# A change to a kernel

A Trainium2 kernel in raw Bass. Each change is traced through the code before it is run; then its result is given, and at the end why.

## The inputs

The reference program's inputs, by name, type and shape:

~~~text
x: float32 [32, 64, 256]
ctx_1024: float32 [32, 1601, 256]
mask_BxSxS2_ik1: int32 [32, 64, 1601]
L0_xattn_Wq: float32 [256, 256]
L0_xattn_bq: float32 [256]
L0_xattn_Wk: float32 [256, 256]
L0_xattn_bk: float32 [256]
L0_xattn_Wv: float32 [256, 256]
L0_xattn_bv: float32 [256]
L0_attn_Wq: float32 [256, 256]
L0_attn_bq: float32 [256]
L0_attn_Wk: float32 [256, 256]
L0_attn_bk: float32 [256]
L0_attn_Wv: float32 [256, 256]
L0_attn_bv: float32 [256]
L0_attn_Wo: float32 [256, 256]
L0_attn_bo: float32 [256]
L0_attn_dp_w1: float32 [256, 128]
L0_attn_dp_b1: float32 [128]
L0_attn_ln_g: float32 [128]
L0_attn_ln_b: float32 [128]
L0_attn_dp_w2: float32 [128, 1]
L0_attn_dp_b2: float32 [1]
L0_attn_g_w1: float32 [1, 16]
L0_attn_g_b1: float32 [16]
L0_attn_g_w2: float32 [16, 1]
L0_attn_g_b2: float32 [1]
L0_ffn_wqkv: float32 [24, 256]
L0_ffn_w1: float32 [8, 1408, 256]
L0_ffn_w2: float32 [8, 256, 704]
~~~

## The kernel

This version passes the check below. Parts that the changes do not touch are left out, as marked.

~~~python
from contextlib import ExitStack
import numpy as np
import concourse.bass as bass
from concourse import mybir
F32 = mybir.dt.float32
BF16 = mybir.dt.bfloat16
F16 = mybir.dt.float16
I32 = mybir.dt.int32
U32 = mybir.dt.uint32
ALU = mybir.AluOpType
ACT = mybir.ActivationFunctionType
AX = mybir.AxisListType
P = 128
B, S, D = 32, 64, 256
NK = 1601
H, DH = 16, 16
E, F, TOP = 8, 704, 2
DC = D // P
TOK = B * S
TILES = TOK // P
KT = -(-NK // P)
# ... lines 22 to 25 left out
OUT = [2 * PW * p for p in range(PAIRS)]
WHOLE = PAIRS - 1
LIFT = 6.0
VW = DH + 1
# ... lines 30 to 41 left out
CH = 512
NCH = TOK // CH
NEWTON = 15
UH = H // 2
CT = CH // P
AUGR = 64 + 3 * H
KPROJ = DC * KC
STRIP = 2 * DH
STACK = 3 * STRIP
ST = 256
NT = (TOP * TOK + E * (ST - 1)) // ST
NH = NT * ST // P
NR = TOP * TILES * E
UN = FT // 2
# ... lines 56 to 62 stand in the diff
VU = -(-KT // 2)
MUNITS = 2 * PAIRS
# ... lines 65 to 78 left out
    for at, (kind, n, banks) in enumerate(uses):
# ... lines 80 to 94 left out
def program(nc, a, out):
    with ExitStack() as ctx:
        def sb(name, shape, dt=F32):
            return ctx.enter_context(nc.sbuf_tensor(name, shape, dt))
        def sem(name):
            return ctx.enter_context(nc.semaphore(name))
        score = ctx.enter_context(nc.psum_tensor("score", [P, 4, 512], F32))
# ... lines 102 to 122 left out
            def step(ins):
                ins.then_inc(s_newton, 1)
                chain[0] = chain[0] + 1
                dve.wait_ge(s_newton, chain[0])
# ... lines 127 to 135 left out
        with ExitStack() as c1:
# ... lines 137 to 217 left out
            def strip(r, c):
                at = STRIP * ((r + c % 2) % 4)
                return slice(at, at + STRIP)
            with nc.Block() as block:
                @block.sync
                def _(sp):
                    sp.dma_start(x_all[:], a["x"].rearrange("(t p) d -> p t d", p=P)).then_inc(x_in, 16)
                    for dst, src in CONSTS:
                        sp.dma_start(dst, src).then_inc(consts_in, 16)
# ... lines 227 to 236 left out
                    def stack_queries(b, j):
                        sp.wait_ge(qb_ready, 2 * b + 2)
                        for r in range(4):
                            for z, src in enumerate((qh, ql, qh)):
                                sp.dma_start(qst[STRIP * z:STRIP * z + STRIP, j].rearrange("p (t r) q -> p t r q", t=DC)[:, :, r],
                                             src[STRIP * r:STRIP * r + STRIP, j].rearrange("p t a q -> p t (a q)")).then_inc(qst_in[j], 16)
# ... lines 243 to 247 left out
                    def stack_keys(b, part):
                        sp.wait_ge(k_kept, KPROJ * b + (KPROJ // 2 if part == 0 else KPROJ))
                        after(sp, st_done, KT * b + (KSPLIT + 1 - KT if part == 0 else 0))
                        for r in range(4):
                            for z, src in enumerate((kh, kh, kl)):
                                for c in (2 * part, 2 * part + 1):
                                    cols = slice(KW * c, min(KW * c + KW, NK))
                                    sp.dma_start(kst[STRIP * z:STRIP * z + STRIP].rearrange("p (t r) k -> p t r k", t=DC)[:, :, r, cols],
                                                 src[strip(r, c), :, cols]).then_inc(stacked[part], 16)
# ... lines 257 to 272 left out
                def _(pool):
                    def add(i):
# ... lines 275 to 316 left out
                def _(dve):
# ... lines 318 to 351 left out
                    def keep_vh(b, j, u):
                        n = KROWS[2 * u]
                        tiles = min(2, KT - 2 * u)
# ... lines 355 to 358 left out
                    def keep_vl(b, j, u):
                        n = KROWS[2 * u]
                        tiles = min(2, KT - 2 * u)
# ... lines 362 to 370 left out
                    def normalize(b, i, j):
                        dve.wait_ge(pv_done, b * KT + KT)
                        if j == 0:
                            after(dve, att_done, i)
                        rows = slice(S * j, S * j + S)
                        for jj in range(2):
                            q = slice(S * jj, S * jj + S)
                            two = o_acc[q, 0:OUT[WHOLE]].rearrange("q (p z w) -> q p z w", z=2, w=PW)
                            one = o_acc[q, OUT[WHOLE]:OUT[WHOLE] + PW]
                            head = slice(DH * jj, DH * jj + DH)
                            dve.tensor_copy(ohigh[q, 0:WHOLE], two[:, :, 0, head]).then_inc(rs_done, 1)
                            dve.tensor_copy(osum[rows, WHOLE, jj], one[:, head]).then_inc(osum_done, 1)
                            dve.reciprocal(rs[rows, 0:WHOLE, jj], two[:, :, 0, 2 * DH]).then_inc(osum_done, 1)
                            dve.reciprocal(rs[rows, WHOLE:PAIRS, jj], one[:, 2 * DH:PW]).then_inc(osum_done, 1)
                        dve.wait_ge(rs_done, b * 2 + 2)
                        for jj in range(2):
                            q = slice(S * jj, S * jj + S)
                            two = o_acc[q, 0:OUT[WHOLE]].rearrange("q (p z w) -> q p z w", z=2, w=PW)
                            dve.tensor_tensor(osum[rows, 0:WHOLE, jj], ohigh[q, 0:WHOLE], two[:, :, 1, DH * jj:DH * jj + DH], ALU.add).then_inc(osum_done, 1)
                    def maxima(b, j, n):
# ... lines 391 to 393 left out
                        dve.tensor_tensor_reduce(junk[:, n % 2], ring[:, 0:2, 0:KW],
                                                 mbias[:, 2 * KW * half:2 * KW * half + 2 * KW].rearrange("p (c k) -> p c k", c=2),
                                                 1.0, -3e38, ALU.add, ALU.max, mx[:, p, half:half + 1]).then_inc(m_read, 1)
                    def shift(b):
                        dve.wait_ge(m_read, b * MUNITS + MUNITS)
                        after(dve, mt_done, b)
                        dve.tensor_reduce(m8[:], mx[:], AX.X, ALU.max).then_inc(m8_done, 1)
                    def spread_shift(b):
                        dve.wait_ge(mt_done, b + 1)
                        rows = slice(64, 64 + PAIRS)
                        dve.scalar_tensor_tensor(qaug[rows], mt_ps.unsqueeze(1).to_broadcast([PAIRS, PAIRS, P]), MOST,
                                                 sel_m[rows].unsqueeze(2).to_broadcast([PAIRS, PAIRS, P]),
                                                 ALU.min, ALU.mult).then_inc(qaug_ready, 1)
                    def prepare_mask(b, i, j):
# ... lines 408 to 410 left out
                        dve.tensor_scalar(mbias[:, 0:NK], msk[:], 1, -BIG, ALU.is_equal, ALU.mult).then_inc(mask_ready, 1)
# ... lines 412 to 430 left out
                    dve.wait_ge(q_kept, DC * NCH)
# ... lines 432 to 435 left out
                def _(act):
# ... lines 437 to 451 left out
                    for n in range(NCH):
                        for t in range(n * (CH // P), (n + 1) * (CH // P)):
                            at = P * t - CH * n
# ... lines 455 to 485 left out
                def _(pe):
# ... lines 487 to 566 left out
                    def values(b, j, kt):
# ... lines 568 to 572 left out
                        for p in range(PAIRS):
                            high, low = ph[0:n, u, p, :], pl[0:n, u, p, :]
                            at, vv, last = OUT[p], v[0:n, j, kt, p], kt == KT - 1
# ... lines 576 to 587 left out
                    def period(b, i, j, do_a, do_b):
                        nb, ni, nj = b + 1, i + j, 1 - j
                        for kind, n in PE_ORDER:
# ... lines 591 to 594 left out
                            elif kind == "K" and do_b:
                                project_k(nb, nj, n)
                            elif kind == "M" and do_b:
                                max_scores(nb, ni, nj, n)
                            elif kind == "V" and do_b:
                                project_v(nb, nj, n)
                            elif kind == "T" and do_b:
# ... lines 602 to 605 left out
                    pe.wait_ge(q_kept, DC * NCH)
                    periods(pe, period)
        with ExitStack() as c2:
            def sb2(name, shape, dt=F32):
# ... lines 610 to 615 stand in the diff
                wq2, wk2, wo2 = (sb3(n, [P, DC, D]) for n in ("wq2", "wk2", "wo2"))
                wvd = sb3("wvd", [P, DC, D + DP])
# ... lines 618 to 644 left out
                CONSTS2 = [(wq2[:], a["aWq"]), (wk2[:], a["aWk"]), (bq2[:], a["abq"]), (bk2[:], a["abk"])]
                CONSTS3 = [(wvd[:, :, 0:D], a["aWv"]), (wvd[:, :, D:D + DP], a["dp_w1"])]
# ... lines 647 to 653 stand in the diff
                N_CONSTS2, N_CONSTS3 = 16 * len(CONSTS2), 16 * len(CONSTS3)
                consts2_in, consts3_in = sem("consts2_in"), sem("consts3_in")
# ... lines 656 to 671 left out
                bo_added, ao_turned, aoT_ready, wo_done, x3_ready = (
                    sem(n) for n in ("bo_added", "ao_turned", "aoT_ready", "wo_done", "x3_ready"))
                r_done, mixed_kept = sem("router_done"), sem("mixed_kept")
# ... lines 675 to 681 stand in the diff
                    return [t - lag] if 0 <= t - lag < TILES else []
                def late(t, lag):
# ... lines 684 to 690 stand in the diff
                with nc.Block() as block:
                    @block.sync
                    def _(sp):
                        for dst, src in CONSTS2:
                            sp.dma_start(dst, src).then_inc(consts2_in, 16)
                        for dst, src in CONSTS3:
                            sp.dma_start(dst, src).then_inc(consts3_in, 16)
# ... lines 698 to 717 left out
                        for n in range(NCH):
                            part = slice(CH * n, CH * n + CH)
                            sp.wait_ge(x3_ready, CT * n + CT)
# ... lines 721 to 726 left out
                    def _(pool):
                        def low_weights(n):
                            k = n % PIECES
                            pool.wait_ge(ws_high, n + 1)
                            pool.tensor_tensor(w_parts[k][:, 1], w_whole[k][:], w_parts[k][:, 0], ALU.subtract).then_inc(ws_low, 1)
                        def queries(t):
                            pool.wait_ge(q2_kept, DC * (t // CT) + DC)
                            after(pool, st2_done, 2 * (t - 1))
                            for z in range(2):
                                pool.tensor_tensor(qb[:, t % 2, z], q2[:, z, :, P * t:P * t + P].unsqueeze(2).to_broadcast([P, DC, 2, P]),
                                                   sel_p[:].unsqueeze(1).unsqueeze(3).to_broadcast([P, DC, 2, P]), ALU.mult).then_inc(qb_ready, 1)
# ... lines 738 to 741 left out
                        pool.tensor_tensor(x_all[:], x_all[:], bo2[:].unsqueeze(1).to_broadcast([P, TILES, D]), ALU.add).then_inc(bo_added, 1)
# ... lines 743 to 753 left out
                    def _(dve):
# ... lines 755 to 763 left out
                        def stats(t, z):
                            dve.bn_stats(ln_st[:, t, :], x_all[:, t, :]).then_inc(st3[z], 1)
# ... lines 766 to 771 left out
                        def normalize(t, z):
                            dve.tensor_scalar(ao[:, t, :], x_all[:, t, :], ln_mv[:, t, 0:1], ln_y[:, t:t + 1],
                                              ALU.subtract, ALU.mult).then_inc(xn3[z], 1)
                        count = [0]
                        def step(ins):
                            ins.then_inc(d_step, 1)
                            count[0] += 1
                            dve.wait_ge(d_step, count[0])
                        def over_tiles(w, n):
                            return w[:].unsqueeze(1).to_broadcast([P, CT, n])
                        def gate_moments(n):
                            first, end = CT * n, CT * n + CT
                            dve.wait_ge(vd_kept, end)
                            for t in range(first, end):
                                dve.bn_stats(ln_st[:, t, :], hd[:, t]).then_inc(hd_st, 1)
                            dve.wait_ge(hd_st, end)
                            for t in range(first, end):
                                dve.bn_aggr(ln_mv[:, t, :], ln_st[:, t, :]).then_inc(hd_mv, 1)
                            dve.wait_ge(hd_mv, end)
                            newton(first, CT)
                        def gate_hidden(n):
                            first, end = CT * n, CT * n + CT
                            for t in range(first, end):
                                dve.tensor_scalar(hd[:, t], hd[:, t], ln_mv[:, t, 0:1], ln_y[:, t:t + 1],
                                                  ALU.subtract, ALU.mult).then_inc(hd_norm, 1)
                            dve.wait_ge(hd_norm, end)
                            h = hd[:, first:end]
                            step(dve.tensor_tensor(h, h, over_tiles(lng, DP), ALU.mult))
                            dve.tensor_tensor(h, h, over_tiles(lnb, DP), ALU.add).then_inc(hd_ready, 1)
                        def gate_drift(n):
                            dve.wait_ge(hd_gelu, n + 1)
                            step(dve.tensor_tensor(hg[:], hg[:], over_tiles(w2d, DP), ALU.mult))
                            step(dve.tensor_reduce(drift[:, 0], hg[:], AX.X, ALU.add))
                            step(dve.tensor_scalar(drift[:, 1], drift[:, 0], b2d[:, 0:1], None, ALU.add))
                            step(dve.tensor_tensor(pre[:, 0], over_tiles(gw1, GW), drift[:, 1].unsqueeze(2).to_broadcast([P, CT, GW]), ALU.mult))
                            dve.tensor_tensor(pre[:, 0], pre[:, 0], over_tiles(gb1, GW), ALU.add).then_inc(pre_ready, 1)
                        def gate_sum(n):
                            dve.wait_ge(pre_gelu, n + 1)
                            step(dve.tensor_tensor(gin[:], pre[:, 1], over_tiles(gw2, GW), ALU.mult))
                            dve.tensor_reduce(gate[:, 0], gin[:], AX.X, ALU.add).then_inc(gin_ready, 1)
                        def gate_values(n):
                            dve.wait_ge(gate_ready, n + 1)
                            dve.wait_ge(clear_done, 4)
                            after(dve, pv2_done, CT * (n - 1))
                            for b in range(2):
                                rows = slice(64 * b, 64 * b + 64)
                                dve.tensor_tensor(v2[rows, n % 2, :, :, b, 0:DH], vb[rows, CT * n:CT * n + CT].rearrange("p t (h d) -> p t h d", h=H),
                                                  gate[rows, 1].unsqueeze(2).unsqueeze(3).to_broadcast([S, CT, H, DH]), ALU.mult).then_inc(v2_ready, 1)
# ... lines 820 to 830 left out
                        for n in range(NCH):
                            for m in range(DC):
                                cols = slice(CH * n, CH * n + CH)
                                for z, (high, kept, dst, bias) in enumerate(((q2h_kept, q2_kept, q2, bq2), (k2h_kept, k2_kept, k2, bk2))):
                                    dve.wait_ge(high, n * DC + m + 1)
                                    dve.scalar_tensor_tensor(dst[:, 1, m, cols], q_bank(z, m), bias[:, m:m + 1], dst[:, 0, m, cols],
                                                             ALU.add, ALU.subtract).then_inc(kept, 1)
# ... lines 838 to 842 left out
                            for t in range(CT * n, CT * n + CT):
                                dve.wait_ge(vd_done, t + 1)
                                dve.tensor_tensor(vb[:, t], out2[t % 2][:, 0:D], bv2[:], ALU.add)
                                dve.tensor_tensor(hd[:, t], out2[t % 2][:, D:D + DP], b1d[:], ALU.add).then_inc(vd_kept, 1)
# ... lines 847 to 850 left out
                        def maxima(t):
                            dve.wait_ge(s2_done, 2 * t + 2)
                            dve.tensor_reduce(m16[:], score[:, 0:2].rearrange("p r (h k) -> p (r h) k", k=S), AX.X, ALU.max).then_inc(m16_done, 1)
                        def spread(t):
# ... lines 855 to 857 left out
                            dve.tensor_tensor(aug2[64:AUGR, t % 2], score[64:AUGR, 0, 0:S].unsqueeze(1).to_broadcast([rows, H, S]),
                                              sel16[64:AUGR].unsqueeze(2).to_broadcast([rows, H, S]), ALU.mult).then_inc(aug2_ready, 1)
                        def outputs(t):
                            dve.wait_ge(pv2_done, t + 1)
                            o = ring[0:S, 0:2, 0:UH * 2 * VW].rearrange("q g (h b w) -> q g h b w", h=UH, b=2)
                            dve.reciprocal(rs2[:], o[:, :, :, :, DH]).then_inc(rs2_done, 1)
                            dve.wait_ge(rs2_done, t + 1)
                            for b in range(2):
                                dve.tensor_tensor(ao[64 * b:64 * b + 64, t, :].rearrange("q (g h d) -> q g h d", g=2, h=UH), o[:, :, :, b, 0:DH],
                                                  rs2[:, :, :, b].unsqueeze(3).to_broadcast([S, 2, UH, DH]), ALU.mult).then_inc(ao_ready, 1)
                        def add_out(t):
                            if t == 0:
                                dve.wait_ge(bo_added, 1)
                            dve.wait_ge(wo_done, t + 1)
                            dve.tensor_tensor(x_all[:, t, :], x_all[:, t, :], o_acc[:, D:2 * D], ALU.add).then_inc(x3_ready, 1)
# ... lines 873 to 911 stand in the diff
                            act.wait_ge(turned[z], t + 1 + (z and 1 - t % 2))
                            src = proj[:, D * (t % 2):D * (t % 2) + D] if z else score[:, t % 2, 0:D]
                            act.activation(qt_all[:, :, P * t:P * t + P], src.rearrange("p (c k) -> p c k", c=DC), ACT.Copy).then_inc(xnT_ready[z], 1)
# ... lines 915 to 923 left out
                        for n in range(NCH):
                            for m in range(DC):
                                for z, (done, kept, dst, bias) in enumerate(((q2_done, q2h_kept, q2, bq2), (k2_done, k2h_kept, k2, bk2))):
                                    act.wait_ge(done, n * DC + m + 1)
                                    act.activation(dst[:, 0, m, CH * n:CH * n + CH], q_bank(z, m), ACT.Identity, bias=bias[:, m:m + 1]).then_inc(kept, 1)
                            if n + 1 < NCH:
                                for t in range(CT * (n + 1), CT * (n + 2)):
                                    keep_turned(t, 0)
                            for k in range(EARLY_W // NCH):
                                high_weights(EARLY_W // NCH * n + k)
# ... lines 934 to 941 left out
                            act.activation(gate[:, 1], gate[:, 0], ACT.Tanh, bias=gb2[:, 0:1]).then_inc(gate_ready, 1)
# ... lines 943 to 948 stand in the diff
                                act.wait_ge(st2_done, 2 * u + 2)
                                after(act, pv2_done, u - 1)
                                act.activation(pT2[:, u % 2], score[:, 2:4].rearrange("p r (h q) -> p (r h) q", q=S), ACT.Exp, scale=0.25).then_inc(exp2_done, 1)
                            for u in tiles(t, 2):
# ... lines 953 to 960 stand in the diff
                                elif at == 3:
                                    gelu_drift(n + 1)
# ... lines 963 to 968 stand in the diff
                            pe.wait_ge(xn3[0], t + 1)
# ... lines 970 to 976 left out
                        for n in range(NCH):
                            pe.wait_ge(xnT_ready[0], CT * (n + 1))
                            for m in range(DC):
                                for z, (w, done, kept) in enumerate(((wq2, q2_done, q2_kept), (wk2, k2_done, k2_kept))):
# ... lines 981 to 984 left out
                                    mm.then_inc(done, 1)
# ... lines 986 to 996 left out
                        def strips(high):
                            for c in range(DC):
                                for bank in range(2):
                                    at = STRIP * (2 * high + bank)
# ... lines 1001 to 1041 left out
                        def values2(t):
# ... lines 1043 to 1045 left out
                            for h in range(H):
                                at = 2 * VW * (h % UH)
# ... lines 1048 to 1051 left out
                        def turn_out(t):
                            pe.wait_ge(ao_ready, 2 * t + 2)
                            after(pe, x3_ready, t)
                            for c in range(DC):
                                mm = pe.transpose(o_acc[:, P * c:P * c + P], ao[:, t, P * c:P * c + P], ident[:])
                            mm.then_inc(ao_turned, 1)
                        def project_out(t):
                            pe.wait_ge(aoT_ready, t + 1)
                            for c in range(DC):
                                mm = pe.matmul(o_acc[:, D:2 * D], aoT[:, t % 2, c, :], wo2[:, c, :], start=(c == 0), stop=(c == DC - 1), skip_group_check=True)
                            mm.then_inc(wo_done, 1)
# ... lines 1063 to 1068 left out
                        def route(t):
                            pe.wait_ge(xnT_ready[1], t + 1)
                            after(pe, mixed_kept, t - t % 2)
                            at = 3 * E * (t % 2)
                            for c in range(DC):
                                mm = pe.matmul(score[:, 1, at:at + 3 * E], qt_all[:, c, P * t:P * t + P], wr[:, c, :],
                                               start=(c == 0), stop=(c == DC - 1), skip_group_check=True)
                            mm.then_inc(r_done, 1)
# ... lines 1077 to 1099 stand in the diff
            upper = c2.enter_context(nc.sbuf_tensor("upper", [P, P], BF16))
            ones16 = c2.enter_context(nc.sbuf_tensor("ones16", [P, P], BF16))
# ... lines 1102 to 1115 stand in the diff
            t88 = c2.enter_context(nc.sbuf_tensor("t88", [P, E, E], F32))
            rank = c2.enter_context(nc.sbuf_tensor("rank", [P, TOP * TILES, E], F32))
            slot = c2.enter_context(nc.sbuf_tensor("slot", [P, 3, TOP * TILES], F32))
            sloti = c2.enter_context(nc.sbuf_tensor("sloti", [P, 3, TOP * TILES], I32))
# ... lines 1120 to 1122 left out
            sval = c2.enter_context(nc.sbuf_tensor("sval", [P, TOP, TILES], F32))
            vals = c2.enter_context(nc.sbuf_tensor("vals", [P, 3, TOP * TILES], F16))
            hot_hi = c2.enter_context(nc.sbuf_tensor("hot_hi", [P, TOP * TILES, NH], F16))
            hot_lo = c2.enter_context(nc.sbuf_tensor("hot_lo", [P, TOP * TILES, P], F16))
            hot_v = c2.enter_context(nc.sbuf_tensor("hot_v", [P, TOP * TILES, 3, NH], F16))
            away = c2.enter_context(nc.sbuf_tensor("away", [P, NH], F32))
            from_row = c2.enter_context(nc.sbuf_tensor("from_row", [P, NH], U32))
            to_row = c2.enter_context(nc.sbuf_tensor("to_row", [P, NH], U32))
# ... lines 1131 to 1137 left out
            hep = c2.enter_context(nc.sbuf_tensor("hep", [P, 2, 2, FT, ST], F16))
            ys = c2.enter_context(nc.sbuf_tensor("ys", [P, 2, 2, D], F32))
# ... lines 1140 to 1149 stand in the diff
            ag_done, sil_done, he_done, heh_ready, hel_ready, y_done, y_kept, sc_done = (
                sem(n) for n in ("ag_done", "sil_done", "he_done", "heh_ready", "hel_ready", "y_done", "y_kept", "rows_added"))
            out_done = sem("out_done")
# ... lines 1153 to 1159 stand in the diff
                                     (vals[:, 0], a["ids"])):
                        sp.dma_start(dst, src).then_inc(iota_in, 16)
# ... lines 1162 to 1175 left out
                    sp.wait_ge(te_ready, 1)
# ... lines 1177 to 1183 left out
                def _(pool):
# ... lines 1185 to 1190 left out
                    def scatter(i):
                        pool.wait_ge(y_kept, 2 * i + 2)
                        after(pool, sc_done, 32 * i)
                        for half in range(2):
                            h = 2 * i + half
                            pool.indirect_dma_start(acc_d, bass.IndirectOffsetOnAxis(ap=to_row[:, h:h + 1], axis=0),
                                                    ys[:, i % 2, half, :], None, compute_op=ALU.add).then_inc(sc_done, 16)
                    pool.wait_ge(rows_ready, 1)
                    pool.wait_ge(xn_stored, 16 * NCH)
                    for i in range(2):
                        gather(i)
                    pool.wait_ge(acc_stored, 16 * (NCH + 1))
# ... lines 1203 to 1209 left out
                def _(dve):
                    dve.memset(he[:], 0.0).then_inc(he_clear, 1)
                    count = [0]
                    def step(ins):
# ... lines 1214 to 1245 stand in the diff
                        step(dve.scalar_tensor_tensor(sval[:, 1], sc2[:, :, 1], VSCALE, sc2[:, :, 3], ALU.mult, ALU.mult))
                        flat = sval[:].rearrange("p k t -> p (k t)")
                        step(dve.tensor_copy(vals[:, 1], flat))
                        step(dve.tensor_tensor(vals[:, 2], flat, vals[:, 1], ALU.subtract))
                    def place():
                        dve.wait_ge(rank_done, 1)
                        step(dve.tensor_scalar(cnt[:, 0], proj[:, NR:NR + E], float(ST - 1), None, ALU.add))
                        step(dve.tensor_scalar(cnt[:, 1], cnt[:, 0], ST.bit_length() - 1, None, ALU.logical_shift_right))
                        step(dve.tensor_scalar(tcount[:, 0], cnt[:, 1], 1.0, None, ALU.max))
                        step(dve.tensor_tensor(t88[:], tri8[:], tcount[:, 0].unsqueeze(1).to_broadcast([P, E, E]), ALU.mult))
                        step(dve.tensor_reduce(tcount[:, 1], t88[:], AX.X, ALU.add))
                        step(dve.tensor_scalar(tcount[:, 2], tcount[:, 1], float(ST), None, ALU.mult))
                        hot = pick[:].rearrange("p k t e -> p (k t) e")
                        step(dve.tensor_tensor(rank[:], proj[:, 0:NR].rearrange("p (n e) -> p n e", e=E),
                                               tcount[:, 2].unsqueeze(1).to_broadcast([P, TOP * TILES, E]), ALU.add))
# ... lines 1261 to 1268 left out
                        for n in range(HOT):
# ... lines 1270 to 1273 left out
                            dve.tensor_tensor(hot_v[:, part], hot_hi[:, part].unsqueeze(2).to_broadcast([P, size, 3, NH]),
                                              vals[:, :, part].rearrange("p v n -> p n v").unsqueeze(3).to_broadcast([P, size, 3, NH]),
                                              ALU.mult).then_inc(hot_ready, 1)
# ... lines 1277 to 1279 left out
                        dve.tensor_scalar(tei[:], tef[:], -1.0, None, ALU.add).then_inc(te_ready, 1)
                        dve.wait_ge(inv_done, 1)
# ... lines 1282 to 1286 left out
                        dve.tensor_tensor(wslot[:], s_ps[:, 0, 2 * NH:3 * NH], wslot[:], ALU.add).then_inc(rows_ready, 1)
                    def low_product(i, u):
# ... lines 1289 to 1292 left out
                        dve.tensor_tensor(hep[:, i % 2, 1, 2 * u:2 * u + 2].rearrange("p t q -> p (t q)"), he[:, g % 2],
                                          hep[:, i % 2, 0, 2 * u:2 * u + 2].rearrange("p t q -> p (t q)"), ALU.subtract).then_inc(hel_ready, 1)
                    def low_rows(i):
                        dve.wait_ge(xh_ready, i + 1)
                        dve.tensor_tensor(xp[:, i % 2, 1].rearrange("p c q -> p (c q)"), out2[i % 2][:, :],
                                          xp[:, i % 2, 0].rearrange("p c q -> p (c q)"), ALU.subtract).then_inc(xl_ready, 1)
                    def gates(i, u):
# ... lines 1300 to 1303 left out
                        if u < UN - 1:
                            dve.tensor_tensor(he[:, g % 2], sil[:, g % 2], score[:, b + 1, :], ALU.mult).then_inc(he_done, 1)
                        else:
                            dve.tensor_tensor(he[:, g % 2, 0:ST], sil[:, g % 2, 0:ST], score[:, b + 1, 0:ST], ALU.mult)
                            dve.tensor_tensor(he[0:64, g % 2, ST:2 * ST], sil[0:64, g % 2, ST:2 * ST], score[0:64, b, ST:2 * ST],
                                              ALU.mult).then_inc(he_done, 1)
                    def keep_y(i):
                        dve.wait_ge(y_done, i + 1)
                        after(dve, sc_done, 32 * (i - 1))
                        for half in range(2):
# ... lines 1314 to 1320 stand in the diff
                    for i in range(NT):
                        gates(i, 0)
# ... lines 1323 to 1335 left out
                def _(act):
# ... lines 1337 to 1351 left out
                    def high_product(i, u):
                        g = UN * i + u
                        act.wait_ge(he_done, g + 1)
# ... lines 1355 to 1365 stand in the diff
                    high_rows(0)
# ... lines 1367 to 1373 left out
                def _(pe):
# ... lines 1375 to 1381 left out
                    def up(i, u):
# ... lines 1383 to 1385 left out
                        for bank, part, block in blocks if u < UN - 1 else blocks[0:3]:
                            at = slice(ST * part, ST * part + ST)
                            for c in range(DC):
                                for z, y in PARTS:
                                    mm = pe.matmul(score[:, 2 * (g % 2) + bank, at], w1p[:, i % 2, c, z, P * block:P * block + P], xp[:, i % 2, y, c, :],
                                                   start=(c == 0 and z == y), stop=(c == DC - 1 and z == 1), skip_group_check=True)
                        mm.then_inc(ag_done, 1)
                    def down(i):
# ... lines 1394 to 1396 left out
                        for half in range(2):
                            for p in range(FT):
                                w = FROWS[p]
                                for z, y in PARTS:
# ... lines 1401 to 1407 stand in the diff
                    mm.then_inc(tot_done, 1)
                    pe.matmul(proj[:, 0:NR], upper[:], pick[:].rearrange("p k t e -> p (k t e)"), start=True, stop=False, skip_group_check=True)
                    pe.wait_ge(tot_kept, 1)
                    for n in range(TOP):
                        mm = pe.matmul(proj[:, 0:NR + E], totb[:, n], before[:, n], start=False, stop=(n == TOP - 1), skip_group_check=True)
                    mm.then_inc(rank_done, 1)
                    size = TOP * TILES // HOT
                    for n in range(TOP * TILES):
                        if n % size == 0:
                            pe.wait_ge(hot_ready, n // size + 1)
                        mm = pe.matmul(s_ps[:, 0, 0:3 * NH], hot_lo[:, n], hot_v[:, n].rearrange("p v h -> p (v h)"),
                                       start=(n == 0), stop=(n == TOP * TILES - 1))
                    mm.then_inc(inv_done, 1)
                    turn_rows(0)
                    pe.wait_ge(rows_ready, 1)
# ... lines 1423 to 1454 left out
    before = np.concatenate([earlier, run[:, None] % E == np.arange(E)], 1).reshape(TOP, P, NR + E).transpose(1, 0, 2)
# ... lines 1456 to 1490 left out
~~~

## The check

Each version is built for the chip and then run in the instruction-level simulator with its race detector on. The run must end, and the outputs must be finite and agree with the reference within bounds. A version can fail by a data race, a semaphore race, a deadlock, NaN or inf, wrong values, a read of memory that it has not written, or a refusal by the build. The simulator fills memory that was never written with NaN and refuses most reads of bytes that still belong to an earlier tile. The race detector takes semaphore waits and drains, with what follows from them, as order. Queue order serves between TensorE's matmuls and transposes, except in the row-tile case below; on another engine it does not order a compute instruction's write after an earlier compute instruction's read, whatever the distance. It also counts as data races, when nothing orders them, two engines on one PSUM bank and 32-partition quadrant, reads included; two matmuls from different row tiles of one tiling mode into one bank and quadrant; and two Pool instructions in which different Q7 cores both read or both write the same 16 partitions, the cores being counted from each operand's start partition. A wait on an engine's compute instruction covers its earlier compute instructions. Most reads of SBUF or PSUM bytes last written under another tensor's name are refused, padding included.

## Change 1, to the kernel above

~~~diff
--- before.py
+++ after.py
@@ -56,7 +56,7 @@
 VSCALE = 1024.0
 WP = 2 * F
 HOT = 4
-N_IOTA = 16 * 10
+N_IOTA = 16 * 9
 KW = -(-NK // (4 * DC)) * DC
 NKP = KC * KW
 KUNITS = [(c + 2 * half, t) for half in range(2) for t in range(DC) for c in range(2)]
@@ -610,6 +610,17 @@
                 return c2.enter_context(nc.sbuf_tensor(name, shape, dt))
             wr = sb2("wr", [P, DC, 3 * E])
             mixed = sb2("mixed", [P, TILES, 3 * E])
+            iota8 = sb2("iota8", [P, E], F32)
+            lg = sb2("lg", [P, TILES, E], F32)
+            pr = sb2("pr", [P, TILES, E, E], F32)
+            red = sb2("red", [P, 2, TILES, E], F32)
+            top = sb2("top", [P, TILES, 8], F32)
+            tix = sb2("tix", [P, TILES, 8], U32)
+            tif = sb2("tif", [P, TILES, TOP], F32)
+            sc2 = sb2("sc2", [P, TILES, 4], F32)
+            pick = sb2("pick", [P, TOP, TILES, E], BF16)
+            soft_in, soft_out, sc_in, sc_out, pick_ready = (
+                sem(n) for n in ("soft_in", "soft_out", "sc_in", "sc_out", "pick_ready"))
             with ExitStack() as c3:
                 def sb3(name, shape, dt=F32):
                     return c3.enter_context(nc.sbuf_tensor(name, shape, dt))
@@ -647,7 +658,7 @@
                 CONSTS3 += [(t[:], a[n].partition_broadcast(P)) for t, n in ((bv2, "abv"), (b1d, "dp_b1"), (bo2, "abo"))]
                 CONSTS3 += [(sel_p[:], a["sel_p"]), (same_q[:], a["same_q"]), (causal[:], a["causal"]), (kcst[:], a["kcst"]),
                             (sel16[64:AUGR], a["sel16"]), (aug2[0:S, 0], a["delta16"]), (aug2[0:S, 1], a["delta16"]),
-                            (wo2[:], a["aWo"]), (wr[:], a["wqkvT"])]
+                            (wo2[:], a["aWo"]), (wr[:], a["wqkvT"]), (iota8[:], a["iota8"].partition_broadcast(P))]
                 CONSTS3 += [(t[:], a[n].partition_broadcast(P)) for t, n in (
                     (lng, "ln_g"), (lnb, "ln_b"), (w2d, "dp_w2"),
                     (gw1, "g_w1"), (gb1, "g_b1"), (gw2, "g_w2"), (b2d, "dp_b2"), (gb2, "g_b2"))]
@@ -675,7 +686,7 @@
                 out2 = (proj, o_acc)
                 N_W = E * PIECES
                 EARLY_W = 8
-                LAST = TILES + 7
+                LAST = TILES + 6
                 def q_bank(z, m):
                     return ring[:, z] if m == 0 else score[:, 2 + z]
                 def tiles(t, lag):
@@ -684,7 +695,7 @@
                     n, half = divmod(t - lag - CT, CT)
                     return [CT * n + 2 * half, CT * n + 2 * half + 1] if 0 <= n < NCH and half < 2 else []
                 def routed(t):
-                    done = [u for v in range(t) for u in late(v, 5)]
+                    done = [u for v in range(t) for u in late(v, 4)]
                     return len(done)
                 def shifts():
                     return range(-1, LAST)
@@ -873,39 +884,73 @@
                         def keep_mixed(t):
                             dve.wait_ge(r_done, t + 2)
                             dve.tensor_copy(mixed[:, t:t + 2].rearrange("p t e -> p (t e)"), score[:, 1, 0:2 * 3 * E]).then_inc(mixed_kept, 2)
+                        q3, k3, v3 = (mixed[:, :, E * n:E * n + E] for n in range(3))
+                        def chunk_tiles(n):
+                            return slice(CT * n, CT * n + CT)
+                        def mix(n):
+                            at = chunk_tiles(n)
+                            dve.wait_ge(mixed_kept, CT * n + CT)
+                            step(dve.tensor_tensor(pr[:, at], q3[:, at].unsqueeze(3).to_broadcast([P, CT, E, E]),
+                                                   k3[:, at].unsqueeze(2).to_broadcast([P, CT, E, E]), ALU.mult))
+                            step(dve.tensor_reduce(red[:, 0, at], pr[:, at], AX.X, ALU.max))
+                            dve.tensor_tensor(pr[:, at], pr[:, at], red[:, 0, at].unsqueeze(3).to_broadcast([P, CT, E, E]),
+                                              ALU.subtract).then_inc(soft_in, 1)
+                        def choose(n):
+                            at = chunk_tiles(n)
+                            dve.wait_ge(soft_out, n + 1)
+                            step(dve.tensor_reduce(red[:, 0, at], pr[:, at], AX.X, ALU.add))
+                            step(dve.reciprocal(red[:, 1, at], red[:, 0, at]))
+                            step(dve.tensor_tensor(pr[:, at], pr[:, at], v3[:, at].unsqueeze(2).to_broadcast([P, CT, E, E]), ALU.mult))
+                            step(dve.tensor_reduce(red[:, 0, at], pr[:, at], AX.X, ALU.add))
+                            step(dve.tensor_tensor(lg[:, at], red[:, 0, at], red[:, 1, at], ALU.mult))
+                            for t in range(CT * n, CT * n + CT):
+                                op = dve.max(top[:, t, :], lg[:, t, :])
+                            step(op)
+                            dve.tensor_tensor(sc2[:, at, 0], top[:, at, 1], top[:, at, 0], ALU.subtract).then_inc(sc_in, 1)
+                            for t in range(CT * n, CT * n + CT):
+                                op = dve.max_index(tix[:, t, :], top[:, t, :], lg[:, t, :])
+                            step(op)
+                            step(dve.tensor_copy(tif[:, at], tix[:, at, 0:TOP]))
+                            for k in range(TOP):
+                                dve.tensor_tensor(pick[:, k, at], iota8[:].unsqueeze(1).to_broadcast([P, CT, E]),
+                                                  tif[:, at, k].unsqueeze(2).to_broadcast([P, CT, E]), ALU.is_equal).then_inc(pick_ready, 1)
                         for t in shifts():
                             n, at = divmod(t, CT)
+                            for u in tiles(t, 3):
+                                add_out(u)
                             for u in tiles(t, -1):
                                 maxima(u)
+                            for u in tiles(t, 3):
+                                dve.wait_ge(x3_ready, u + 1)
+                                stats(u, 1)
                             if t == -1:
                                 gate_sum(0)
+                            if at == 0 and n < NCH:
+                                gate_values(n)
+                            if at == 2 and 0 <= n < NCH - 1:
+                                gate_drift(n + 1)
+                            if at == 3 and 0 < n <= NCH:
+                                for u in range(CT * (n - 1), CT * n):
+                                    normalize(u, 1)
                             for u in tiles(t, -1):
                                 spread(u)
-                            for u in late(t, 5)[0:1]:
+                            for u in late(t, 4)[0:1]:
                                 keep_mixed(u)
-                            if at == 0 and n < NCH:
-                                gate_values(n)
                             for u in tiles(t, 1):
                                 outputs(u)
-                            for u in tiles(t, 3):
-                                add_out(u)
-                                dve.wait_ge(x3_ready, u + 1)
-                                stats(u, 1)
-                            if 0 <= n < NCH - 1:
-                                if at == 0:
-                                    gate_moments(n + 1)
-                                elif at == 1:
-                                    gate_hidden(n + 1)
-                                elif at == 2:
-                                    gate_drift(n + 1)
-                                else:
-                                    gate_sum(n + 1)
-                            if at == CT - 1 and 0 < n <= NCH:
+                            if at == 0 and 0 <= n < NCH - 1:
+                                gate_moments(n + 1)
+                            if at == 1 and 0 <= n < NCH - 1:
+                                gate_hidden(n + 1)
+                            if at == 1 and n >= 2:
+                                mix(n - 2)
+                            if at == 2 and 0 < n <= NCH:
                                 moments(1, CT * (n - 1), CT * n)
-                                normalize(CT * (n - 1), 1)
-                                normalize(CT * (n - 1) + 1, 1)
-                                normalize(CT * (n - 1) + 2, 1)
-                                normalize(CT * (n - 1) + 3, 1)
+                            if at == 3 and 0 <= n < NCH - 1:
+                                gate_sum(n + 1)
+                            if at == 3 and n >= 2:
+                                choose(n - 2)
+                        choose(NCH - 1)
                     @block.scalar
                     def _(act):
                         def keep_turned(t, z):
@@ -943,6 +988,13 @@
                         gelu_hidden(0)
                         gelu_drift(0)
                         tanh_gate(0)
+                        def soften(n):
+                            act.wait_ge(soft_in, n + 1)
+                            flat = pr[:, CT * n:CT * n + CT].rearrange("p t e j -> p (t e j)")
+                            act.activation(flat, flat, ACT.Exp).then_inc(soft_out, 1)
+                        def weigh(n):
+                            act.wait_ge(sc_in, n + 1)
+                            act.activation(sc2[:, CT * n:CT * n + CT, 1], sc2[:, CT * n:CT * n + CT, 0], ACT.Exp).then_inc(sc_out, 1)
                         for t in shifts():
                             n, at = divmod(t, CT)
                             for u in tiles(t, 0):
@@ -953,8 +1005,12 @@
                                 act.wait_ge(ao_turned, u + 1)
                                 after(act, wo_done, u - 1)
                                 act.activation(aoT[:, u % 2], o_acc[:, 0:D].rearrange("p (c k) -> p c k", c=DC), ACT.Copy).then_inc(aoT_ready, 1)
-                            for u in late(t, 4):
+                            for u in late(t, 3):
                                 keep_turned(u, 1)
+                            if at == 2 and n >= 2:
+                                soften(n - 2)
+                            if at == 0 and n >= 3:
+                                weigh(n - 3)
                             if 0 <= n < NCH - 1:
                                 if at == 2:
                                     gelu_hidden(n + 1)
@@ -963,6 +1019,8 @@
                                     tanh_gate(n + 1)
                             for u in tiles(t, 0):
                                 high_weights(EARLY_W + u)
+                        soften(NCH - 1)
+                        weigh(NCH - 1)
                     @block.tensor
                     def _(pe):
                         def turn_x(t):
@@ -1077,23 +1135,22 @@
                         pe.wait_ge(k2_kept, DC * NCH)
                         pe.wait_ge(vd_kept, TILES)
                         for t in shifts():
+                            for u in tiles(t, 3):
+                                project_out(u)
                             for u in tiles(t, 0):
                                 scores2_t(u)
-                            for u in tiles(t, 3):
-                                project_out(u)
                             for u in tiles(t, -1):
                                 scores2(u)
+                            for u in tiles(t, 2):
+                                turn_out(u)
                             for u in tiles(t, 1):
                                 values2(u)
                             for u in tiles(t, -1):
                                 turn_maxima2(u)
-                            for u in late(t, 5):
+                            for u in late(t, 4):
                                 route(u)
-                            for u in tiles(t, 2):
-                                turn_out(u)
-                            for u in late(t, 4):
+                            for u in late(t, 3):
                                 turn_late(u)
-            iota8 = c2.enter_context(nc.sbuf_tensor("iota8", [P, E], F32))
             iota_lo = c2.enter_context(nc.sbuf_tensor("iota_lo", [P, P], F32))
             iota_hi = c2.enter_context(nc.sbuf_tensor("iota_hi", [P, NH], F32))
             iota_t = c2.enter_context(nc.sbuf_tensor("iota_t", [1, NT], F32))
@@ -1102,14 +1159,6 @@
             before = c2.enter_context(nc.sbuf_tensor("before", [P, TOP, NR + E], BF16))
             tri8 = c2.enter_context(nc.sbuf_tensor("tri8", [P, E, E], F32))
             spare = c2.enter_context(nc.sbuf_tensor("spare", [P, NH], F32))
-            lg = c2.enter_context(nc.sbuf_tensor("lg", [P, TILES, E], F32))
-            pr = c2.enter_context(nc.sbuf_tensor("pr", [P, TILES, E, E], F32))
-            red = c2.enter_context(nc.sbuf_tensor("red", [P, 2, TILES, E], F32))
-            top = c2.enter_context(nc.sbuf_tensor("top", [P, TILES, 8], F32))
-            tix = c2.enter_context(nc.sbuf_tensor("tix", [P, TILES, 8], U32))
-            tif = c2.enter_context(nc.sbuf_tensor("tif", [P, TILES, TOP], F32))
-            sc2 = c2.enter_context(nc.sbuf_tensor("sc2", [P, TILES, 4], F32))
-            pick = c2.enter_context(nc.sbuf_tensor("pick", [P, TOP, TILES, E], BF16))
             totb = c2.enter_context(nc.sbuf_tensor("totb", [P, TOP, P], BF16))
             cnt = c2.enter_context(nc.sbuf_tensor("cnt", [P, 2, E], I32))
             tcount = c2.enter_context(nc.sbuf_tensor("tcount", [P, 3, E], F32))
@@ -1140,10 +1189,9 @@
             iota_in = sem("iota_in")
             w1_in, w2_in = ([sem(f"{n}{j}") for j in range(2)] for n in ("w1_in", "w2_in"))
             he_clear = sem("he_clear")
-            rt, soft_in, soft_out, sc_in, sc_out = (
-                sem(n) for n in ("router_step", "soft_in", "soft_out", "sc_in", "sc_out"))
-            pick_ready, tot_done, tot_kept, rank_done, te_ready, hot_ready, inv_done, rows_ready = (
-                sem(n) for n in ("pick_ready", "totals_done", "totals_kept", "rank_done", "tile_expert_ready",
+            rt = sem("router_step")
+            tot_done, tot_kept, rank_done, te_ready, hot_ready, inv_done, rows_ready = (
+                sem(n) for n in ("totals_done", "totals_kept", "rank_done", "tile_expert_ready",
                                  "hot_ready", "slots_inverted", "rows_ready"))
             xg_in, xt_done, xh_ready, xl_ready = ([sem(f"rows_in{j}") for j in range(3)], sem("rows_turned"),
                                                   sem("rows_high_ready"), sem("rows_low_ready"))
@@ -1153,7 +1201,7 @@
             with nc.Block() as block:
                 @block.sync
                 def _(sp):
-                    for dst, src in ((iota8[:], a["iota8"].partition_broadcast(P)), (iota_lo[:], a["iota_lo"].partition_broadcast(P)),
+                    for dst, src in ((iota_lo[:], a["iota_lo"].partition_broadcast(P)),
                                      (iota_hi[:], a["iota_hi"].partition_broadcast(P)), (iota_t[:], a["iota_t"]),
                                      (upper[:], a["upper"]), (ones16[:], a["ones16"]), (before[:], a["before"]),
                                      (tri8[:], a["tri8"].partition_broadcast(P)), (spare[:], a["spare"]),
@@ -1214,32 +1262,8 @@
                         ins.then_inc(rt, 1)
                         count[0] += 1
                         dve.wait_ge(rt, count[0])
-                    q, k, v3 = (mixed[:, :, E * n:E * n + E] for n in range(3))
-                    def route():
-                        step(dve.tensor_tensor(pr[:], q.unsqueeze(3).to_broadcast([P, TILES, E, E]),
-                                               k.unsqueeze(2).to_broadcast([P, TILES, E, E]), ALU.mult))
-                        step(dve.tensor_reduce(red[:, 0], pr[:], AX.X, ALU.max))
-                        dve.tensor_tensor(pr[:], pr[:], red[:, 0].unsqueeze(3).to_broadcast([P, TILES, E, E]), ALU.subtract).then_inc(soft_in, 1)
-                        dve.wait_ge(soft_out, 1)
-                        step(dve.tensor_reduce(red[:, 0], pr[:], AX.X, ALU.add))
-                        step(dve.reciprocal(red[:, 1], red[:, 0]))
-                        step(dve.tensor_tensor(pr[:], pr[:], v3.unsqueeze(2).to_broadcast([P, TILES, E, E]), ALU.mult))
-                        step(dve.tensor_reduce(red[:, 0], pr[:], AX.X, ALU.add))
-                        step(dve.tensor_tensor(lg[:], red[:, 0], red[:, 1], ALU.mult))
-                        for t in range(TILES):
-                            op = dve.max(top[:, t, :], lg[:, t, :])
-                        step(op)
-                        dve.tensor_tensor(sc2[:, :, 0], top[:, :, 1], top[:, :, 0], ALU.subtract).then_inc(sc_in, 1)
-                        for t in range(TILES):
-                            op = dve.max_index(tix[:, t, :], top[:, t, :], lg[:, t, :])
-                        step(op)
-                        step(dve.tensor_copy(tif[:], tix[:, :, 0:TOP]))
-                        dve.wait_ge(iota_in, N_IOTA)
-                        for n in range(TOP):
-                            dve.tensor_tensor(pick[:, n], iota8[:].unsqueeze(1).to_broadcast([P, TILES, E]),
-                                              tif[:, :, n].unsqueeze(2).to_broadcast([P, TILES, E]), ALU.is_equal).then_inc(pick_ready, 1)
                     def weigh_slots():
-                        dve.wait_ge(sc_out, 1)
+                        dve.wait_ge(sc_out, NCH)
                         step(dve.tensor_scalar(sc2[:, :, 2], sc2[:, :, 1], 1.0, None, ALU.add))
                         step(dve.reciprocal(sc2[:, :, 3], sc2[:, :, 2]))
                         dve.tensor_scalar(sval[:, 0], sc2[:, :, 3], VSCALE, None, ALU.mult)
@@ -1314,7 +1338,7 @@
                             h = 2 * i + half
                             dve.tensor_scalar(ys[:, i % 2, half, :], s_ps[:, i % 2, D * half:D * half + D], wslot[:, h:h + 1],
                                               1.0 / (VSCALE * WSCALE * WSCALE), ALU.mult, ALU.mult).then_inc(y_kept, 1)
-                    route()
+                    dve.wait_ge(iota_in, N_IOTA)
                     weigh_slots()
                     place()
                     low_rows(0)
@@ -1355,11 +1379,6 @@
                         if u == 0:
                             after(act, y_done, i - 1)
                         act.activation(hep[:, i % 2, 0, 2 * u:2 * u + 2].rearrange("p t q -> p (t q)"), he[:, g % 2], ACT.Copy).then_inc(heh_ready, 1)
-                    act.wait_ge(soft_in, 1)
-                    flat = pr[:].rearrange("p t e j -> p (t e j)")
-                    act.activation(flat, flat, ACT.Exp).then_inc(soft_out, 1)
-                    act.wait_ge(sc_in, 1)
-                    act.activation(sc2[:, :, 1], sc2[:, :, 0], ACT.Exp).then_inc(sc_out, 1)
                     act.wait_ge(tot_done, 1)
                     act.activation(totb[:].rearrange("p k q -> p (k q)"), o_acc[:, 0:TOP * P], ACT.Copy).then_inc(tot_kept, 1)
                     act.wait_ge(he_clear, 1)
@@ -1401,7 +1420,8 @@
                                     mm = pe.matmul(s_ps[:, i % 2, D * half:D * half + D], hep[0:w, i % 2, z, p, P * half:P * half + P], w2p[0:w, i % 2, y, p, :],
                                                    start=(p == 0 and z == y), stop=(p == FT - 1 and z == 1), skip_group_check=True)
                         mm.then_inc(y_done, 1)
-                    pe.wait_ge(pick_ready, TOP)
+                    pe.wait_ge(iota_in, N_IOTA)
+                    pe.wait_ge(pick_ready, TOP * NCH)
                     for n in range(TOP):
                         mm = pe.matmul(o_acc[:, P * n:P * n + P], pick[:, n].rearrange("p t e -> p (t e)"), ones16[:],
                                        start=True, stop=True, skip_group_check=True)
~~~

### Trace

1. The hunks in order.
- `N_IOTA` goes from 160 to 144.
- `iota8, lg, pr, red, top, tix, tif, sc2, pick` and five semaphores move to the start of `c2`, before `c3`.
- `CONSTS3` gains `iota8`.
- `LAST` is 22 instead of 23, and `routed` uses `late(v, 4)`.
- DVE gains `mix` and `choose` per chunk of 4 tiles, and its loop is reordered.
- ACT gains `soften` and `weigh`, and `keep_turned(u, 1)` moves to lag 3.
- PE puts `project_out` first and `turn_out` before `values2`, with lags 4 and 3 for `route` and `turn_late`.
- The last block loses `route()` and its two ACT Exp calls. Its waits become `sc_out >= NCH` and `pick_ready >= TOP * NCH`, and PE and DVE wait on `iota_in`.

2. Constants. TOK = 2048, TILES = 16, CT = 4, NCH = 4. The old sync list had ten entries (iota8, iota_lo, iota_hi, iota_t, upper, ones16, before, tri8, spare, ids). Nine remain, so 144 is the full count. `N_CONSTS3` is computed after the additions to `CONSTS3`, so it covers iota8. DVE's wait on `consts3_in` is in left-out lines; the same group holds `lng`, read by `gate_hidden` long before `choose` reads `iota8`. A full-count wait there covers both.

3. Do the shifts reach every tile? `shifts()` is -1..21. `late(t, 3)` gives pairs at t = 7, 8, 11, 12, 15, 16, 19, 20; `late(t, 4)` gives them at 8, 9, 12, 13, 16, 17, 20, 21. The last pair, 14 and 15, routes at t = 21, the last trip. `moments` runs at t = 6, 10, 14, 18, `normalize` at 7, 11, 15, 19. `stats(u, 1)` has u = t - 3, so tile 3 is done at t = 6 and tile 15 at t = 18, each ahead of its `moments`. All tiles are covered.

4. The new router pieces. `mix` runs at t = 9, 13, 17, 21 for chunks 0..3; `soften` at t = 10, 14, 18 and after the loop; `choose` at 11, 15, 19 and after it; `weigh` at 12, 16, 20 and after it. For chunk 0, `keep_mixed(0)` runs at t = 8 and `keep_mixed(2)` at t = 9 before `mix(0)`, making `mixed_kept` 4, which `dve.wait_ge(mixed_kept, CT * n + CT)` requires. For chunk 3, t = 20 and 21 make it 16. Final counts are `soft_in`, `soft_out`, `sc_in`, `sc_out` = 4 and `pick_ready` = 2 * 4 = 8. The next block asks for exactly 4 and 8.

5. Data order inside the pieces. In `mix` the product and maximum are each followed by `step`, a completion wait. The subtraction signals `soft_in`, ACT does Exp in place after it, and `choose` starts with `soft_out >= n + 1`. The overwrite of `red[:, 0, at]` therefore follows the subtraction's read through ACT. In `choose` every producer has a `step` before its reader; the four `max` calls are covered by the wait on the last. `sc2` column 0 is written before `sc_in`; ACT writes column 1. Different chunks use disjoint tile slices, so ACT on one and DVE on another do not meet. The Trainium skill's Vector engine page warns that a same-engine read after write needs a semaphore; these steps supply it.

6. Are the operands legal? `[P, 4, 8, 8]` broadcasts, `max` over eight values, U32 indices and the bf16 `is_equal` result keep their old forms with fewer tiles. All are SBUF operands. Each moved tensor is written under its own name before reading: `pr` by `mix`, `lg`, `top`, `tix` in `choose`, `iota8` by DMA.

7. Does moving `add_out` and `project_out` to the front break `o_acc`? At trip t PE runs `project_out(t-3)`, which waits `aoT_ready >= t-2`, so ACT has read columns 0:D. DVE's `add_out(t-3)` waits `wo_done`. PE's `turn_out(t-2)` then waits `after(pe, x3_ready, t-2)`, satisfied only when `add_out(t-3)` has read the bank. ACT reads after `ao_turned`, and the next project waits for ACT. The single bank is never shared unordered.

8. Could trip t form a cycle? Take t = 10. DVE's early `gate_drift(3)` waits `hd_gelu >= 4`, from ACT's `gelu_hidden(3)`. ACT first needs `st2_done` for tile 10, `ao_turned` for tile 8, and `soft_in` from `mix(0)` at t = 9. PE reaches `turn_out(8)` after `project_out(7)`, `scores2_t(10)` and `scores2(11)`; it needs `ao_ready` from `outputs(8)` at DVE trip 9 and `add_out(7)`, DVE's first item of trip 10. None needs the DVE items after `gate_drift`. Had `turn_out` remained behind `turn_maxima2`, it would still need only `maxima(11)`, also earlier. Left-out waits of `scores2_t` on other engines are read as waits on earlier trips.

9. Other early waits. At t = 8 `gate_values(2)` needs `tanh_gate(2)` from ACT trip 7, fed by `gate_sum(2)` at the end of DVE trip 7. ACT trip 7 first keeps tiles 0 and 1 turned; PE's `turn_late(0)` needs `normalize(0, 1)`, earlier in DVE trip 7, and `maxima(8)`, earlier still. At t = 0 `gate_values(0)` needs only `tanh_gate(0)`, before ACT's loop. These close.

10. `keep_mixed` before `outputs`: at t = 8 it waits for routes 0 and 1, behind `values2(7)` and `turn_maxima2(9)`. The first needs exp of tile 7 and older outputs, the second `m16_done`. Neither needs `outputs(7)`. At t = 21 the scores are long finished and `route(14)` needs ACT trip 20, whose `weigh(2)` comes after the turned copies.

11. Score bank 1: `route` writes it after `turn_maxima2(t+1)`, hence after `maxima(t+1)` read it. `scores2(t+2)` must then wait for `keep_mixed` of trip t. The line using `routed` is left out; its lag and `route`'s both become 4 and `route` still follows `scores2` in a trip, so the count keeps its relation.

12. `normalize` writes `ao[:, 0:4]` at t = 7. `add_out(3)` at t = 6 waited `wo_done >= 4`, after PE's transposes of those tiles. `ln_mv` and `ln_st` for chunk 0 were last used by the gate code under `hd_mv` and `hd_norm` waits. `gate_moments(2)` at t = 4 writes tiles 8..11, so the gap between `moments` and `normalize` loses nothing.

13. Last block. PE reads `ones16`, `upper`, `before` after its own `iota_in` wait, which replaces the order once inherited through `pick_ready`. DVE waits `iota_in` before `weigh_slots`. `pick` is reread by DVE in `place` after `rank_done`, behind PE's `pick_ready` wait.

14. Space. The move adds 32 + 512 + 4096 + 1024 + 512 + 512 + 128 + 256 + 512 = 7584 bytes per partition while `c3` lives. The `c3` sizes are left out, so the total cannot be formed; it remains the main uncertainty. Semaphores are only relocated.

15. Weighing. No race, cycle or count error stands. The riskiest new access is PE's earlier `turn_out` into the `o_acc` bank that `add_out` reads, closed by `after(pe, x3_ready, t)`; next is the SBUF growth. The forecast is a pass.

Verdict before the run: it passes the check (chance of passing: 82 in 100).

### Result

The version passed the check. It also gave the right result on a Trainium2 chip.

## Why change 1 passed

A near version read memory that it had not written, or went out of bounds:

~~~text
RuntimeError: Attempt to read data for sbuf tensor ones16 (id: 116) accessed memory that's potentially conflicting with
  - wq2 (line 626, 
~~~

From that version to this one:

~~~diff
--- before.py
+++ after.py
@@ -1421,4 +1421,5 @@
                                                    start=(p == 0 and z == y), stop=(p == FT - 1 and z == 1), skip_group_check=True)
                         mm.then_inc(y_done, 1)
+                    pe.wait_ge(iota_in, N_IOTA)
                     pe.wait_ge(pick_ready, TOP * NCH)
                     for n in range(TOP):
~~~

The easiest place to break is the last block's first matmul, which reads `ones16[:]`. `ones16` is declared after `c3` closes and is filled by the sync queue's DMAs, each counted on `iota_in`. In the earlier kernel, DVE ran `dve.wait_ge(iota_in, N_IOTA)` in `route()` before the `pick` comparisons that raised `pick_ready`. PE's wait on `pick_ready` therefore also covered the constants.

The change moves those comparisons into `choose`, in the preceding block. `pick_ready` reaches TOP * NCH = 8 there, through instructions that wait on none of the last block's DMAs, so it no longer says anything about `ones16`. PE's own `pe.wait_ge(iota_in, N_IOTA)` restores the order. With `iota8` gone from the list, nine DMAs add 16 each, and 144 means all have landed.

The near version differs only by lacking that PE wait. Its message names a read of `ones16` conflicting with `wq2`, a tensor of the closed `c3`: the read found bytes still belonging to `wq2`, because the DMA had not yet replaced them. The check's refusal of bytes last written under another tensor's name decides this. The Trainium skill's DMA page gives the chip side: the data has landed only at the full increment. The near version's result on a chip is not run.

The trace in hindsight. The forecast was right. Step 13 decided it: PE's own `iota_in` wait "replaces the order once inherited through `pick_ready`", which the near version's message confirms. Step 15 ranked `turn_out` as the riskiest access instead, though no run shows a failure there. One detail is incomplete: step 9 says that `gate_values(0)` "needs only `tanh_gate(0)`", but it also runs `dve.wait_ge(clear_done, 4)`, whose producers are in left-out lines; Step 2 assumed a left-out wait on `consts3_in`, step 8 guessed the waits of `scores2_t`, step 11 relied on the left-out line using `routed`, and step 14 left the space total open at 7584 added bytes. The simulator pass settles these for the check, and the build shows that the tensors fit; the chip result is one right output.

To carry over. When the producer of a semaphore moves to an earlier block, list what waiters inherited through it, here the landing of `ones16`, `upper` and `before`, and check that each such reader still waits for that DMA count, itself or through a signal raised behind another engine's wait for it.
